# A change to a kernel

A Trainium2 kernel in raw Bass. Each change is traced through the code before it is run; then its result is given, and at the end why.

## The inputs

From the reference program:

~~~python
kernel_name = 'mk_seq_preln_d1_jaxref_r8_2ebc8a'
_drawn_inputs = setup_inputs
def setup_inputs(seed: int=0):
    np.random.seed(seed)
    _w = jnp.asarray
    def _L0_attn_setup():
        import jax, jax.numpy as jnp
        import numpy as np
        HIDDEN = 256
        N_HEADS = 16
        HEAD_DIM = HIDDEN // N_HEADS
        def rotate_half(x):
            x1, x2 = jnp.split(x, 2, axis=-1)
            return jnp.concatenate([-x2, x1], axis=-1)
        key = jax.random.key(seed)
        k0, k1, k2, k3, k4 = jax.random.split(key, 5)
        B, S = (1, 256)
        scale = 1.0 / np.sqrt(HIDDEN)
        return {'hidden_states': jax.random.normal(k0, (B, S, HIDDEN), dtype=jnp.float32), 'Wq': jax.random.normal(k1, (HIDDEN, HIDDEN), dtype=jnp.float32) * scale, 'Wk': jax.random.normal(k2, (HIDDEN, HIDDEN), dtype=jnp.float32) * scale, 'Wv': jax.random.normal(k3, (HIDDEN, HIDDEN), dtype=jnp.float32) * scale, 'Wo': jax.random.normal(k4, (HIDDEN, HIDDEN), dtype=jnp.float32) * scale, 'gate': jnp.zeros((1, N_HEADS, 1, 1), dtype=jnp.float32)}
    _L0_attn_in = _L0_attn_setup()
    def _L0_ffn_setup():
        import jax, jax.numpy as jnp
        import numpy as np
        B, S, D, H = (4, 256, 256, 1024)
        def fwht(x):
            orig_shape = x.shape
            n = orig_shape[-1]
            x = x.reshape(-1, n)
            h = 1
            while h < n:
                xb = x.reshape(-1, n // (2 * h), 2, h)
                a = xb[:, :, 0, :]
                b = xb[:, :, 1, :]
                x = jnp.stack([a + b, a - b], axis=2).reshape(-1, n)
                h *= 2
            scale = jnp.asarray(1.0 / np.sqrt(n), dtype=x.dtype)
            return (x * scale).reshape(orig_shape)
        key = jax.random.key(seed)
        kx, k1, k2, k3 = jax.random.split(key, 4)
        x = jax.random.normal(kx, (B, S, D), dtype=jnp.float32)
        W1 = jax.random.normal(k1, (H, D), dtype=jnp.float32) * (1.0 / np.sqrt(D))
        W2 = jax.random.normal(k2, (D, H), dtype=jnp.float32) * (1.0 / np.sqrt(H))
        W3 = jax.random.normal(k3, (H, D), dtype=jnp.float32) * (1.0 / np.sqrt(D))
        return {'x': x, 'W1': W1, 'W2': W2, 'W3': W3}
    _L0_ffn_in = _L0_ffn_setup()
    _d = {'L0_attn_hidden_states': _L0_attn_in['hidden_states'], 'L0_attn_Wq': _L0_attn_in['Wq'], 'L0_attn_Wk': _L0_attn_in['Wk'], 'L0_attn_Wv': _L0_attn_in['Wv'], 'L0_attn_Wo': _L0_attn_in['Wo'], 'L0_attn_gate': _L0_attn_in['gate'], 'L0_ffn_W1': _L0_ffn_in['W1'], 'L0_ffn_W2': _L0_ffn_in['W2'], 'L0_ffn_W3': _L0_ffn_in['W3']}
    _x0 = _d['L0_attn_hidden_states']
    _d['L0_attn_hidden_states'] = jax.random.normal(jax.random.fold_in(jax.random.key(seed), 1), (4, 256, 256), dtype=_x0.dtype)
    del _x0
    return _d
def setup_inputs(seed=0):
    import zlib
    import numpy as np
    out = dict(_drawn_inputs(seed))
    spreads = {'L0_attn_gate': (0.0, 2.0)}
    factors = {}
    for name, (base, spread) in spreads.items():
        noise = np.random.default_rng([zlib.crc32(name.encode()), seed]).standard_normal(out[name].shape)
        drawn = base * np.exp(spread * noise) if base else spread * noise
        out[name] = jnp.asarray(drawn.astype(out[name].dtype))
    for name, factor in factors.items():
        out[name] = (out[name] * factor).astype(out[name].dtype)
    return out
~~~

## The kernel

This version passes the check below. Parts that the changes do not touch are left out, as marked.

~~~python
from contextlib import ExitStack
import numpy as np
import concourse.bass as bass
from concourse import mybir
F32 = mybir.dt.float32
F32R = mybir.dt.float32r
ALU = mybir.AluOpType
ACT = mybir.ActivationFunctionType
AX = mybir.AxisListType
P = 128
NB, S, D = 4, 256, 256
NH, HD = 16, 16
FF = 1024
TT = S // P
DC = D // P
FC = FF // P
NG = NH // 4
HH = NH // DC
STRIP = 32
VW = HD + 1
MAXROW = 64
EPS = 1e-5
SCALE = HD ** -0.5
C_ID, C_HAD, C_COS, C_SIN, C_MASK = 0, P, 2 * P, 2 * P + S, 2 * P + 2 * S
NCONST = C_MASK + HH
# ... lines 26 to 40 left out
def build(nc, x, wqT, wkT, wvT, woT, gate, w1T, w3T, w2T, const, out):
    with ExitStack() as ctx:
        def sb(name, shape, dt=F32):
            return ctx.enter_context(nc.sbuf_tensor(name, shape, dt))
        def sem(name):
            return ctx.enter_context(nc.semaphore(name))
        def bank(name):
            return ctx.enter_context(nc.psum_tensor(name, [P, 2, 256], F32))
# ... lines 49 to 110 left out
        parts = nc.dram_tensor("parts", [NB, 2, DC, 2, P, S], F32, kind="Internal").ap()
# ... lines 112 to 133 left out
        ROUNDS = range(-1, NB + 1)
        def chunk(b, c):
            return FC * b + c if 0 <= b < NB else None
        def chunk_bank(n):
            return (exp_bank if n % FC in (7, 0, 1, 2) else score_bank)[n % 2]
        def has(b):
            return 0 <= b < NB
        PIECES = (slice(0, 2), slice(2, 3), slice(3, 4))
        NP = len(PIECES)
        LN_ORDER = []
# ... lines 144 to 149 left out
        LN = {key: n for n, key in enumerate(LN_ORDER)}
        def xn_read(n):
            which, b = LN_ORDER[n]
            return (hT_ps if which == 1 else h2T_ps), b + 1
        @block.sync
        def _(sp):
            def xv(ap, b):
                return ap[b].rearrange("(t p) d -> p t d", p=P)
# ... lines 158 to 172 left out
            def write_parts(b, c):
                for half, (t, ready) in enumerate(((part_hi, part_hi_s), (part_lo, part_lo_s))):
                    sp.wait_ge(ready, DC * b + c + 1)
                    sp.dma_start(parts[b, half, c].rearrange("m p n -> p m n"), t[:, c].bitcast(F32)).then_inc(parts_out[c], 16)
            def load_stacks(b, c):
                sp.wait_ge(parts_out[c], 32 * (b + 1))
                if b == 0:
                    sp.wait_ge(stack_zero, 2)
                else:
                    sp.wait_ge(exp_ps, NH * (b - 1) + HH * (c + 1))
                for m, stack, slots in ((0, q_stack, (0, 1, 0)), (1, k_stack, (0, 0, 1))):
                    for s, half in enumerate(slots):
                        sp.dma_start(stack[HD * s:HD * s + HD, HH * c:HH * c + HH, :].bitcast(F32),
                                     parts[b, half, c, m].rearrange("(h d) n -> d h n", d=HD)).then_inc(stack_in[c], 16)
            def load_max(b):
                sp.wait_ge(nm_lo_s, b + 1)
                sp.dma_start(q_stack[MAXROW + 1:MAXROW + 2, :, :].rearrange("o h (t n) -> o (h t) n", t=TT).bitcast(F32),
                             nmT_lo[:].bitcast(F32)).then_inc(maxrow_in, 16)
            def store(b):
                sp.wait_ge(y_s, b + 1)
                sp.dma_start(xv(out, b), xs[:, b]).then_inc(y_out, 16)
# ... lines 194 to 209 left out
        def _(act):
# ... lines 211 to 218 left out
            def evac_hT(b):
                act.wait_ge(hT_ps, b + 1)
                if b >= 1:
                    act.wait_ge(v_ps, b)
                act.activation(hT_hi[:], misc_bank[0][:], ACT.Copy).then_inc(hT_hi_s, 1)
            def split_parts(b, c):
                act.wait_ge(rope_sum, DC * b + c + 1)
                if b >= 1:
                    act.wait_ge(parts_out[c], 32 * b)
                act.activation(part_hi[:, c], roped[:, c], ACT.Copy).then_inc(part_hi_s, 1)
            def evac_v(b):
                act.wait_ge(v_ps, b + 1)
                if b < 2:
                    act.wait_ge(v_const, 4)
                else:
                    act.wait_ge(pv_group, NG * (b - 1))
                act.activation(v_strips[b % 2][:, :, :, 0:HD],
                               misc_bank[0][:].rearrange("p t (h e) -> p t h e", e=HD), ACT.Copy).then_inc(v_sb, 1)
            def exp_elu(b):
                act.wait_ge(neg_s, b + 1)
                act.activation(elu, elu, ACT.Exp).then_inc(elu_s, 1)
            def evac_kfT(b):
                act.wait_ge(kfT_ps, b + 1)
                if b >= 1:
                    act.wait_ge(mem_ps, b)
                act.activation(kfT[:], misc_bank[0][:], ACT.Copy).then_inc(kfT_sb, 1)
            def evac_lin(b, u):
                act.wait_ge(lin_ps, 2 * b + u + 1)
                if b == 0:
                    act.wait_ge(w1_lo_s, 1)
                else:
                    act.wait_ge(comb_s, NP * b)
                act.activation(lin[:, 2 * u:2 * u + 2, :], misc_bank[u][:], ACT.Copy).then_inc(lin_sb, 1)
            def split_max(b):
                act.wait_ge(maxT_ps, b + 1)
                if b >= 1:
                    act.wait_ge(maxrow_in, 32 * b)
                act.activation(nmT_hi[:], pv_bank[0:TT * NH, 0, 0:P], ACT.Copy, scale=-1.0).then_inc(nm_hi_s, 1)
                act.wait_ge(nm_hi_s, b + 1)
                act.dma_start(q_stack[MAXROW:MAXROW + 1, :, :].rearrange("o h (t n) -> o (h t) n", t=TT).bitcast(F32),
                              nmT_hi[:].bitcast(F32)).then_inc(maxrow_in, 16)
            def exp_head(b, h):
                act.wait_ge(exp_ps, NH * b + h + 1)
                if NH * b + h >= 8:
                    act.wait_ge(pv_group, (NH * b + h - 8) // 4 + 1)
                act.activation(prob[:, h % 8], exp_bank[h % 2][:], ACT.Exp, scale=SCALE).then_inc(prob_s, 1)
            def evac_att(b, u):
                gs = PIECES[u]
                act.wait_ge(pv_group, NG * b + gs.stop)
                if b >= 1:
                    act.wait_ge(wo_ps, b)
                src = (pv_bank[:], pv_bank[:, 0:1], misc_bank[1][:, 0:1])[u]
                act.activation(att[:, gs, :], src, ACT.Copy).then_inc(att_sb, 1)
            def evac_h2T(b):
                act.wait_ge(h2T_ps, b + 1)
                if b >= 1:
                    act.wait_ge(up_ps, FC * b)
                act.activation(h2T_hi[:], pv_bank[:], ACT.Copy).then_inc(h2T_hi_s, 1)
            def ffn_tanh(n):
                act.wait_ge(up_ps, n + 1)
                if n == 0:
                    act.wait_ge(w1_lo_s, 1)
                if n >= 3:
                    act.wait_ge(hid_hi_s, n - 2)
                    act.wait_ge(hid_lo_s, n - 2)
                act.activation(ffn_work[n % 3], chunk_bank(n)[:, 0, :], ACT.Tanh, scale=0.5).then_inc(tanh_s, 1)
            def split_hid(n):
                act.wait_ge(hid_s, n + 1)
                if n >= 3:
                    act.wait_ge(down_ps, n - 2)
                act.activation(hid_hi[:, n % 3, :], ffn_work[n % 3], ACT.Copy).then_inc(hid_hi_s, 1)
            def ffn_step(n):
                if n is not None:
                    ffn_tanh(n)
                    if n % FC >= 1:
                        split_hid(n - 1)
            def split_wide(m):
                act.wait_ge(w13_in[m], 16)
                act.activation(w13_hi[:, m], wide_raw[:, m], ACT.Copy).then_inc(w13_hi_s, 1)
            def evac_hadamard(u):
                act.wait_ge(had_ps, u + 1)
                act.activation(w2_raw[:, 2 * u:2 * u + 2, :], exp_bank[u % 2][:], ACT.Copy, scale=1.0 / 64).then_inc(had_sb, 1)
            def split_w2():
                act.wait_ge(fly, 6)
                act.activation(w2_hi[:], w2_b, ACT.Copy).then_inc(w2_hi_s, 1)
            evac_hT(0)
            for m in range(2):
                split_wide(m)
            for r in ROUNDS:
                if has(r + 1):
                    split_parts(r + 1, 0)
                if has(r - 2):
                    ffn_tanh(chunk(r - 2, 7))
                if has(r + 1):
                    split_parts(r + 1, 1)
                if has(r - 2):
                    split_hid(chunk(r - 2, 7))
                if has(r - 1):
                    evac_h2T(r - 1)
                if has(r + 1):
                    evac_v(r + 1)
                if r < 0:
                    evac_hT(1)
                    evac_hadamard(0)
                    evac_hadamard(1)
                    exp_elu(0)
                    evac_hadamard(2)
                    evac_hadamard(3)
                    evac_kfT(0)
                    continue
                ffn_step(chunk(r - 1, 0))
                ffn_step(chunk(r - 1, 1))
                ffn_step(chunk(r - 1, 2))
                if has(r):
                    split_max(r)
                    evac_lin(r, 0)
                    evac_lin(r, 1)
                ffn_step(chunk(r - 1, 3))
                for h in range(NH):
                    if has(r):
                        exp_head(r, h)
                    if h in (2, 6, 12):
                        ffn_step(chunk(r - 1, {2: 4, 6: 5, 12: 6}[h]))
                    if h == 5 and has(r + 1):
                        exp_elu(r + 1)
                    if h == 8 and has(r + 2):
                        evac_hT(r + 2)
                    if h == 11 and has(r):
                        evac_att(r, 0)
                    if h == 14 and has(r - 1):
                        if r == NB:
                            ffn_tanh(chunk(r - 1, 7))
                        split_hid(chunk(r - 1, 6))
                if has(r):
                    evac_att(r, 1)
                if has(r + 1):
                    evac_kfT(r + 1)
                if has(r):
                    evac_att(r, 2)
                if r == 0:
                    split_w2()
            split_hid(chunk(NB - 1, 7))
        @block.gpsimd
        def _(pool):
            pool.memset(mhalf[:], -0.5).then_inc(mhalf_set, 1)
            pool.memset(q_stack[:].bitcast(F32), 0.0).then_inc(stack_zero, 1)
            def ln_power(n):
                if n == 0:
                    pool.wait_ge(mhalf_set, 1)
                pool.wait_ge(ln_ve, n + 1)
                if n >= 1:
                    pool.wait_ge(ln_xn, TT * n)
                pool.tensor_tensor(rstd[:], var_eps[:], mhalf[:], ALU.pow).then_inc(ln_rstd, 1)
            def rope_sums(b, c):
                pool.wait_ge(feat_s, b)
                pool.wait_ge(part_hi_s, DC * b)
                pool.wait_ge(part_lo_s, DC * b)
                pool.wait_ge(rope_prod, 4 * b + 2 * c + 2)
                pool.tensor_tensor(roped[:, c], prod[:, 2 * c], prod[:, 2 * c + 1],
                                   (ALU.subtract, ALU.add)[c]).then_inc(rope_sum, 1)
            def low_parts(b):
                for c in range(DC):
                    pool.wait_ge(part_hi_s, DC * b + c + 1)
                    pool.wait_ge(parts_out[c], 32 * b)
                    pool.tensor_tensor(part_lo[:, c], roped[:, c], part_hi[:, c].bitcast(F32), ALU.subtract).then_inc(part_lo_s, 1)
            def negative_part(b):
                pool.wait_ge(rope_sum, DC * (b + 1))
                pool.tensor_scalar(elu, roped[:], 0.0, None, ALU.min).then_inc(neg_s, 1)
            def hid_low(n):
                if n is None:
                    return
                pool.wait_ge(hid_hi_s, n + 1)
                if n >= 3:
                    pool.wait_ge(down_ps, n - 2)
                pool.tensor_tensor(hid_lo[:, n % 3, :], ffn_work[n % 3], hid_hi[:, n % 3, :].bitcast(F32),
                                   ALU.subtract).then_inc(hid_lo_s, 1)
            def norm_linear(b):
                pool.wait_ge(rden_s, (NP + 1) * b + 1)
                v = lin.rearrange("p g n -> p (g n)")
                pool.tensor_tensor(v, v, rden, ALU.mult).then_inc(norm_lin, 1)
            ln_power(0)
            pool.memset(k_stack[:].bitcast(F32), 0.0).then_inc(k_zero, 1)
            pool.wait_ge(k_zero, 1)
            pool.memset(k_stack[MAXROW:MAXROW + 2].bitcast(F32), 1.0).then_inc(stack_zero, 1)
            pool.wait_ge(stack_zero, 2)
            ln_power(1)
            pool.memset(wo[:], 0.0).then_inc(wo_zero, 1)
            pool.wait_ge(w13_hi_s, 2)
            pool.tensor_tensor(w13_lo[:, 1], wide_raw[:, 1], w13_hi[:, 1].bitcast(F32), ALU.subtract).then_inc(w3_lo_s, 1)
            for r in range(0, NB + 1):
                if has(r + 1):
                    rope_sums(r + 1, 0)
                if has(r - 1):
                    ln_power(LN[(2, r - 1)])
                if has(r + 1):
                    rope_sums(r + 1, 1)
                hid_low(chunk(r - 2, 7))
                if has(r + 1):
                    low_parts(r + 1)
                    negative_part(r + 1)
                hid_low(chunk(r - 1, 0))
                hid_low(chunk(r - 1, 1))
                for c in range(2, FC if r == NB else FC - 1):
                    hid_low(chunk(r - 1, c))
                    if c == 3 and has(r + 2):
                        ln_power(LN[(1, r + 2)])
                    if c == 3 and has(r):
                        norm_linear(r)
                if r == 0:
                    pool.wait_ge(w2_hi_s, 1)
                    pool.tensor_tensor(w2_lo[:], w2_b, w2_hi[:].bitcast(F32), ALU.subtract).then_inc(w2_lo_s, 1)
        @block.vector
        def _(dve):
            def zeros_and_ones():
                for k in range(2):
                    dve.memset(v_strips[k][:], 0.0).then_inc(v_const, 1)
                dve.memset(mem[:], 0.0).then_inc(mem_zero, 1)
                dve.wait_ge(v_const, 2)
                for k in range(2):
                    dve.memset(v_strips[k][:, :, :, HD:VW], 1.0).then_inc(v_const, 1)
            def ln_statistics(n):
                which, b = LN_ORDER[n]
                if which == 1:
                    dve.wait_ge(x_in[b], 16)
                else:
                    dve.wait_ge(x2_s, b + 1)
                if n >= 1:
                    dve.wait_ge(ln_mv, TT * n)
                for tt in range(TT):
                    dve.bn_stats(stats[:, tt, :], xs[:, b, tt, :]).then_inc(ln_stats, 1)
                if n >= 1:
                    dve.wait_ge(ln_xn, TT * n)
                for tt in range(TT):
                    dve.wait_ge(ln_stats, TT * n + tt + 1)
                    dve.bn_aggr(mv[:, tt, :], stats[:, tt, :]).then_inc(ln_mv, 1)
                dve.wait_ge(ln_mv, TT * (n + 1))
                if n >= 1:
                    dve.wait_ge(ln_rstd, n)
                dve.tensor_scalar(var_eps[:], mv[:, :, 1], EPS, None, ALU.add).then_inc(ln_ve, 1)
            def ln_normalise(n):
                which, b = LN_ORDER[n]
                dve.wait_ge(ln_rstd, n + 1)
                if n >= 1:
                    dve.wait_ge(*xn_read(n - 1))
                for tt in range(TT):
                    dve.tensor_scalar(xn[:, tt, :], xs[:, b, tt, :], mv[:, tt, 0:1], rstd[:, tt:tt + 1],
                                      ALU.subtract, ALU.mult).then_inc(ln_xn, 1)
            def low_hT(b):
                dve.wait_ge(hT_hi_s, b + 1)
                dve.tensor_tensor(hT_lo[:], misc_bank[0][:], hT_hi[:].bitcast(F32), ALU.subtract).then_inc(hT_lo_s, 1)
            def low_h2T(b):
                dve.wait_ge(h2T_hi_s, b + 1)
                dve.tensor_tensor(h2T_lo[:], pv_bank[:], h2T_hi[:].bitcast(F32), ALU.subtract).then_inc(h2T_lo_s, 1)
            def row_maxima(b, heads):
                for h in heads:
                    n = NH * b + h
                    dve.wait_ge(score_ps, n + 1)
                    if h == 0 and b >= 1:
                        dve.wait_ge(maxT_ps, b)
                    dve.tensor_reduce(rowmax[:, h, :], score_bank[h % 2][:], AX.X, ALU.max).then_inc(rowmax_s, 1)
            def rope_product(b, k):
                if b == 0:
                    dve.wait_ge(const_in, 16)
                else:
                    dve.wait_ge(rope_sum, 2 * b)
                    dve.wait_ge(feat_s, b)
                dve.wait_ge(qk_ps, 2 * (b + 1))
                c, table = ((0, cos2), (1, sin2), (1, cos2), (0, sin2))[k]
                dve.tensor_tensor(prod[:, k], misc_bank[c][:], table, ALU.mult).then_inc(rope_prod, 1)
            def first_rope_sums():
                for c, op in enumerate((ALU.subtract, ALU.add)):
                    dve.wait_ge(rope_prod, 2 * c + 2)
                    dve.tensor_tensor(roped[:, c], prod[:, 2 * c], prod[:, 2 * c + 1], op).then_inc(rope_sum, 1)
            def first_low_parts():
                for c in range(DC):
                    dve.wait_ge(part_hi_s, c + 1)
                    dve.tensor_tensor(part_lo[:, c], roped[:, c], part_hi[:, c].bitcast(F32), ALU.subtract).then_inc(part_lo_s, 1)
            def first_negative_part():
                dve.wait_ge(rope_sum, DC)
                dve.tensor_scalar(elu, roped[:], 0.0, None, ALU.min).then_inc(neg_s, 1)
            def features(b):
                dve.wait_ge(elu_s, b + 1)
                if b >= 1:
                    dve.wait_ge(lin_ps, 2 * b)
                dve.scalar_tensor_tensor(out=feat[:].rearrange("p c m n -> p (c m n)"),
                                         in0=roped[:].rearrange("p c m n -> p (c m n)"), scalar=1.0,
                                         in1=elu.rearrange("p c m n -> p (c m n)"),
                                         op0=ALU.add, op1=ALU.max).then_inc(feat_s, 1)
            def memory_strips(b):
                dve.wait_ge(mem_ps, b + 1)
                if b == 0:
                    dve.wait_ge(mem_zero, 1)
                else:
                    dve.wait_ge(lin_ps, 2 * b)
                for c in range(DC):
                    dve.tensor_tensor(mem[:, c, :, 0:VW],
                                      misc_bank[0][:, c, 0:HH * VW].rearrange("p (h e) -> p h e", e=VW),
                                      mask, ALU.mult).then_inc(mem_sb, 1)
            def weights(b, use):
                n = (NP + 1) * b + use
                groups = slice(0, NG) if use == 0 else PIECES[use - 1]
                cols = slice(groups.start * S, groups.stop * S)
                blocks = den_cols[:, cols].rearrange("p (k n) -> p k n", n=STRIP)
                if use == 0:
                    dve.wait_ge(lin_sb, 2 * (b + 1))
                    src = lin
                    if b == 0:
                        dve.wait_ge(gate_s, 3)
                        dve.wait_ge(fly, 6)
                        dve.wait_ge(had_ps, 4)
                    else:
                        dve.wait_ge(ginv_s, n)
                        dve.wait_ge(norm_att, NP * b)
                else:
                    dve.wait_ge(att_sb, NP * b + use)
                    src = att[:, groups, :]
                    dve.wait_ge(inv_s, n)
                dve.transpose(den_cols[:, cols], src.rearrange("p g n -> p (g n)")).then_inc(dencol_s, 1)
                dve.wait_ge(dencol_s, n + 1)
                if n >= 1:
                    dve.wait_ge(ginv_s, n)
                dve.reciprocal(inv[:, groups].rearrange("p g k -> p (g k)"), blocks[:, :, HD]).then_inc(inv_s, 1)
                dve.wait_ge(inv_s, n + 1)
                if n >= 1:
                    dve.wait_ge(rden_s, n)
                gw = gate2[:, 1 if use == 0 else 0, groups]
                width = [P, groups.stop - groups.start, S // STRIP]
                dve.tensor_tensor(ginv[:, groups], inv[:, groups], gw.unsqueeze(2).broadcast_to(width), ALU.mult).then_inc(ginv_s, 1)
                dve.wait_ge(ginv_s, n + 1)
                if use > 0:
                    dve.wait_ge(norm_lin, b + 1)
                full = [P, width[1] * width[2], STRIP]
                dve.transpose(rden[:, cols].rearrange("p (k n) -> p k n", n=STRIP),
                              ginv[:, groups].rearrange("p g k -> p (g k)").unsqueeze(2).broadcast_to(full)).then_inc(rden_s, 1)
            def combine(b, u):
                weights(b, u + 1)
                dve.wait_ge(rden_s, (NP + 1) * b + u + 2)
                gs = PIECES[u]
                piece = att[:, gs, :].rearrange("p g n -> p (g n)")
                dve.tensor_tensor(piece, piece, rden[:, gs.start * S:gs.stop * S], ALU.mult).then_inc(norm_att, 1)
                dve.wait_ge(norm_att, NP * b + u + 1)
                dve.wait_ge(norm_lin, b + 1)
                dve.tensor_tensor(piece, piece, lin[:, gs, :].rearrange("p g n -> p (g n)"), ALU.add).then_inc(comb_s, 1)
            def first_residual(b):
                dve.wait_ge(wo_ps, b + 1)
                dve.tensor_tensor(xs[:, b], xs[:, b], pv_bank[:], ALU.add).then_inc(x2_s, 1)
            def low_max(b):
                dve.wait_ge(nm_hi_s, b + 1)
                if b >= 1:
                    dve.wait_ge(maxrow_in, 32 * b)
                dve.scalar_tensor_tensor(out=nmT_lo[:], in0=pv_bank[0:TT * NH, 0, 0:P], scalar=-1.0,
                                         in1=nmT_hi[:].bitcast(F32), op0=ALU.mult, op1=ALU.subtract).then_inc(nm_lo_s, 1)
            def ffn_gate(n):
                if n is None:
                    return
                work = ffn_work[n % 3]
                dve.wait_ge(tanh_s, n + 1)
                dve.scalar_tensor_tensor(out=work, in0=work, scalar=1.0, in1=chunk_bank(n)[:, 0, :],
                                         op0=ALU.add, op1=ALU.mult).then_inc(gated_s, 1)
                dve.wait_ge(gated_s, n + 1)
                dve.tensor_tensor(work, work, chunk_bank(n)[:, 1, :], ALU.mult).then_inc(hid_s, 1)
            def second_residual(b):
                dve.wait_ge(down_ps, FC * (b + 1))
                dve.wait_ge(ln_xn, TT * (LN[(2, b)] + 1))
                dve.tensor_tensor(xs[:, b], xs[:, b], down_bank[:], ALU.add).then_inc(y_s, 1)
            def gate_weights():
                dve.wait_ge(gate_exp, 1)
                dve.tensor_scalar(gsum[:], gexp[:], 1.0, None, ALU.add).then_inc(gate_s, 1)
                dve.wait_ge(gate_s, 1)
                dve.reciprocal(gate2[:, 1], gsum[:]).then_inc(gate_s, 1)
                dve.wait_ge(gate_s, 2)
                dve.tensor_scalar(gate2[:, 0], gate2[:, 1], -1.0, 1.0, ALU.mult, ALU.add).then_inc(gate_s, 1)
            def butterfly(s):
                if s == 0:
                    dve.wait_ge(had_sb, 4)
                    dve.wait_ge(w3_lo_s, 1)
                else:
                    dve.wait_ge(fly, 2 * s)
                src, dst = ((w2_raw, w2_b), (w2_b, w2_raw), (w2_raw, w2_b))[s]
                i, o = (v.rearrange("p (o k i) n -> p o k (i n)", k=2, i=4 >> s) for v in (src, dst))
                for k, op in enumerate((ALU.add, ALU.subtract)):
                    dve.tensor_tensor(o[:, :, k], i[:, :, 0], i[:, :, 1], op).then_inc(fly, 1)
            zeros_and_ones()
            ln_statistics(0)
            ln_normalise(0)
            for m in range(3):
                dve.wait_ge(wqkv_hi_s, m + 1)
                dve.tensor_tensor(wqkv_lo[:, m], wqkv_raw[:, m], wqkv_hi[:, m].bitcast(F32), ALU.subtract).then_inc(wqkv_lo_s, 1)
                if m == 0:
                    low_hT(0)
            ln_statistics(1)
            for k in range(4):
                rope_product(0, k)
            first_rope_sums()
            ln_normalise(1)
            first_low_parts()
            first_negative_part()
            low_hT(1)
            dve.wait_ge(w13_hi_s, 1)
            dve.tensor_tensor(w13_lo[:, 0], wide_raw[:, 0], w13_hi[:, 0].bitcast(F32), ALU.subtract).then_inc(w1_lo_s, 1)
            gate_weights()
            features(0)
            butterfly(0)
            memory_strips(0)
            for r in range(0, NB + 1):
                for h in range(NH):
                    if has(r):
                        row_maxima(r, (h,))
                    if h == 13 and has(r - 2):
                        second_residual(r - 2)
                    if h == 1 and has(r - 1):
                        combine(r - 1, 2)
                    if 3 <= h < 7 and has(r + 1):
                        rope_product(r + 1, h - 3)
                    if h == 4 and has(r - 1):
                        first_residual(r - 1)
                        ln_statistics(LN[(2, r - 1)])
                    if h == 7:
                        ffn_gate(chunk(r - 2, 7))
                    if h == 5 and has(r - 1):
                        ln_normalise(LN[(2, r - 1)])
                    if h == 9 and has(r - 1):
                        low_h2T(r - 1)
                    if h in (12, 14):
                        ffn_gate(chunk(r - 1, h // 2 - 6))
                ffn_gate(chunk(r - 1, 2))
                if has(r):
                    low_max(r)
                    if r == 0:
                        butterfly(1)
                        butterfly(2)
                ffn_gate(chunk(r - 1, 3))
                if has(r):
                    weights(r, 0)
                if has(r + 2):
                    ln_statistics(LN[(1, r + 2)])
                ffn_gate(chunk(r - 1, 4))
                if has(r + 2):
                    ln_normalise(LN[(1, r + 2)])
                if has(r + 1):
                    features(r + 1)
                ffn_gate(chunk(r - 1, 5))
                if has(r + 2):
                    low_hT(r + 2)
                if has(r):
                    combine(r, 0)
                ffn_gate(chunk(r - 1, 6))
                if has(r):
                    combine(r, 1)
                if has(r + 1):
                    memory_strips(r + 1)
            ffn_gate(chunk(NB - 1, 7))
            second_residual(NB - 1)
        @block.tensor
        def _(pe):
            free = {}
            def claim(bank):
                if bank.name in free:
                    pe.wait_ge(*free[bank.name])
                return bank
            def three(out_ap, lhs, rhs, start, stop, **kw):
                pe.matmul(out_ap, lhs[0], rhs[0], start=start, stop=False, **kw)
                pe.matmul(out_ap, lhs[0], rhs[1], start=False, stop=False, **kw)
                return pe.matmul(out_ap, lhs[1], rhs[0], start=False, stop=stop, **kw)
            def transpose_rows(n):
                which, b = LN_ORDER[n]
                done, reader = ((hT_ps, hT_lo_s), (h2T_ps, h2T_lo_s))[which - 1]
                if n == 0:
                    pe.wait_ge(const_in, 16)
                pe.wait_ge(ln_xn, TT * (n + 1))
                bank = claim(misc_bank[0] if which == 1 else pv_bank)
                for c in range(DC):
                    for tt in range(TT):
                        mm = pe.transpose(bank[:, c, tt * P:tt * P + P], xn[:, tt, c * P:c * P + P], ident)
                mm.then_inc(done, 1)
                free[bank.name] = (reader, b + 1)
            def project_qk(b, part):
                if part == 0:
                    pe.wait_ge(hT_hi_s, b + 1)
                    pe.wait_ge(hT_lo_s, b + 1)
                if part < 2 and b == 0:
                    pe.wait_ge(wqkv_hi_s, part + 1)
                    pe.wait_ge(wqkv_lo_s, part + 1)
                c, m = divmod(part, 2)
                bank = claim(misc_bank[c]) if m == 0 else misc_bank[c]
                cols = slice(c * P, c * P + P)
                for k in range(DC):
                    mm = three(bank[:, m, :], (wqkv_hi[:, m, k, cols], wqkv_lo[:, m, k, cols]),
                               (hT_hi[:, k, :], hT_lo[:, k, :]), k == 0, k == DC - 1)
                if m == 1:
                    mm.then_inc(qk_ps, 1)
                free[bank.name] = (rope_prod, 4 * (b + 1))
            def project_v(b, tt):
                if b == 0:
                    pe.wait_ge(wqkv_hi_s, 3)
                    pe.wait_ge(wqkv_lo_s, 3)
                bank = claim(misc_bank[0]) if tt == 0 else misc_bank[0]
                rows = slice(tt * P, tt * P + P)
                for k in range(DC):
                    mm = three(bank[:, tt, :], (hT_hi[:, k, rows], hT_lo[:, k, rows]),
                               (wqkv_hi[:, 2, k, :], wqkv_lo[:, 2, k, :]), k == 0, k == DC - 1)
                if tt == TT - 1:
                    mm.then_inc(v_ps, 1)
                free[bank.name] = (v_sb, b + 1)
            def scores(b, heads):
                for h in heads:
                    if h % HH == 0:
                        pe.wait_ge(stack_in[h // HH], 96 * (b + 1))
                    bank = claim(score_bank[h % 2])
                    for tt in range(TT):
                        mm = pe.matmul(bank[:, tt, :], q_stack[0:MAXROW, h, tt * P:tt * P + P], k_stack[0:MAXROW, h, :],
                                       start=True, stop=True)
                    mm.then_inc(score_ps, 1)
                    free[bank.name] = (rowmax_s, NH * b + h + 1)
            def transpose_max(b):
                pe.wait_ge(rowmax_s, NH * (b + 1))
                bank = claim(pv_bank)
                pe.transpose(bank[0:TT * NH, 0, 0:P], rowmax[:].rearrange("p h t -> p (h t)"), ident).then_inc(maxT_ps, 1)
                free[bank.name] = (nm_lo_s, b + 1)
            def shifted_scores(b, h):
                if h == 0:
                    pe.wait_ge(maxrow_in, 32 * (b + 1))
                bank = claim(exp_bank[h % 2])
                for tt in range(TT):
                    mm = pe.matmul(bank[:, tt, :], k_stack[:, h, tt * P:tt * P + P], q_stack[:, h, :],
                                   start=True, stop=True)
                mm.then_inc(exp_ps, 1)
                free[bank.name] = (prob_s, NH * b + h + 1)
            def product_v(b, g, tt):
                if g == 0 and tt == 0:
                    pe.wait_ge(v_sb, b + 1)
                bank, half = (pv_bank, g % 2) if g < 3 else (misc_bank[1], 0)
                if tt == 0:
                    pe.wait_ge(prob_s, NH * b + 4 * g + 4)
                    if g != 1:
                        claim(bank)
                for j in range(4):
                    h = 4 * g + j
                    mm = pe.matmul(bank[STRIP * j:STRIP * j + STRIP, half, :], v_strips[b % 2][:, tt, h, :],
                                   prob[:, h % 8, tt, :], start=(tt == 0), stop=(tt == TT - 1))
                if tt == TT - 1:
                    mm.then_inc(pv_group, 1)
                free[bank.name] = (att_sb, NP * b + (1, 1, 2, 3)[g])
            def transpose_features(b):
                pe.wait_ge(feat_s, b + 1)
                bank = claim(misc_bank[0])
                for tt in range(TT):
                    for c in range(DC):
                        mm = pe.transpose(bank[:, tt, c * P:c * P + P], feat[:, c, 1, tt * P:tt * P + P], ident)
                mm.then_inc(kfT_ps, 1)
                free[bank.name] = (kfT_sb, b + 1)
            def memory(b):
                pe.wait_ge(kfT_sb, b + 1)
                pe.wait_ge(v_sb, b + 1)
                bank = claim(misc_bank[0])
                for c in range(DC):
                    for tt in range(TT):
                        mm = pe.matmul(bank[:, c, 0:HH * VW], kfT[:, tt, c * P:c * P + P],
                                       v_strips[b % 2][:, tt, HH * c:HH * c + HH, 0:VW],
                                       start=(tt == 0), stop=(tt == TT - 1))
                mm.then_inc(mem_ps, 1)
                free[bank.name] = (mem_sb, 2 * (b + 1))
            def read_memory(b, c):
                pe.wait_ge(mem_sb, 2 * (b + 1))
                bank = claim(misc_bank[c])
                for u in range(2):
                    mm = pe.matmul(bank[:, u, :], mem[:, c, 4 * u:4 * u + 4, :].rearrange("p h e -> p (h e)"),
                                   feat[:, c, 0, :], start=True, stop=True)
                mm.then_inc(lin_ps, 1)
                free[bank.name] = (lin_sb, 2 * b + c + 1)
            def project_out(b, g):
                if g == 0 and b == 0:
                    pe.wait_ge(wo_in, 64)
                pe.wait_ge(comb_s, NP * b + (1, 1, 2, 3)[g])
                bank = claim(pv_bank) if g == 0 else pv_bank
                for tt in range(TT):
                    mm = pe.matmul(bank[:, tt, :], att[:, g, tt * P:tt * P + P], wo[:, g, :],
                                   start=(g == 0 and tt == 0), stop=(g == NG - 1), skip_group_check=True)
                if g == NG - 1:
                    mm.then_inc(wo_ps, 1)
                free[bank.name] = (x2_s, b + 1)
            def ffn_up(n, m):
                if n is None:
                    return
                b, c = divmod(n, FC)
                if m == 0 and c == 0:
                    if b == 0:
                        pe.wait_ge(w13_hi_s, 2)
                        pe.wait_ge(w1_lo_s, 1)
                        pe.wait_ge(w3_lo_s, 1)
                    pe.wait_ge(h2T_hi_s, b + 1)
                    pe.wait_ge(h2T_lo_s, b + 1)
                bank = claim(chunk_bank(n)) if m == 0 else chunk_bank(n)
                cols = slice(c * P, c * P + P)
                for k in range(DC):
                    mm = three(bank[:, m, :], (w13_hi[:, m, k, cols], w13_lo[:, m, k, cols]),
                               (h2T_hi[:, k, :], h2T_lo[:, k, :]), k == 0, k == DC - 1)
                if m == 1:
                    mm.then_inc(up_ps, 1)
                free[bank.name] = (hid_s, n + 1)
            def ffn_down(n):
                if n is None:
                    return
                b, c = divmod(n, FC)
                if n == 0:
                    pe.wait_ge(w2_hi_s, 1)
                    pe.wait_ge(w2_lo_s, 1)
                pe.wait_ge(hid_hi_s, n + 1)
                pe.wait_ge(hid_lo_s, n + 1)
                bank = claim(down_bank) if c == 0 else down_bank
                for tt in range(TT):
                    rows = slice(tt * P, tt * P + P)
                    mm = three(bank[:, tt, :], (hid_hi[:, n % 3, rows], hid_lo[:, n % 3, rows]),
                               (w2_hi[:, c, :], w2_lo[:, c, :]), c == 0 and tt == 0, c == FC - 1,
                               skip_group_check=True)
                mm.then_inc(down_ps, 1)
                free[bank.name] = (y_s, b + 1)
            def hadamard(u):
                if u == 0:
                    pe.wait_ge(w2_in, 16)
                bank = claim(exp_bank[u % 2])
                for k in range(2):
                    mm = pe.matmul(bank[:, k, :], had, w2_raw[:, 2 * u + k, :], start=True, stop=True)
                mm.then_inc(had_ps, 1)
                free[bank.name] = (had_sb, u + 1)
            UP_AT = ((),) * 10 + ((0,), (1,), (2,), (3,), (4,), (5,))
            UP_IN_EXP = {0: (4, 0), 1: (4, 1), 3: (5, 0), 4: (5, 1), 8: (6, 0), 11: (6, 1)}
            DOWN_IN_EXP = {2: 2, 7: 3, 12: 4}
            transpose_rows(0)
            for part in range(4):
                project_qk(0, part)
            for tt in range(TT):
                project_v(0, tt)
            transpose_rows(1)
            for u in range(4):
                hadamard(u)
            transpose_features(0)
            memory(0)
            for r in range(0, NB + 1):
                for h in range(NH):
                    if has(r):
                        scores(r, (h,))
                    if h < 4 and has(r + 1):
                        project_qk(r + 1, h)
                    if 1 <= h < 5 and has(r - 1):
                        project_out(r - 1, h - 1)
                    if h in (9, 10) and has(r + 1):
                        project_v(r + 1, h - 9)
                    if h == 8 and has(r - 1):
                        transpose_rows(LN[(2, r - 1)])
                    if h in (5, 6):
                        ffn_up(chunk(r - 2, 7), h - 5)
                    if h == 11:
                        ffn_down(chunk(r - 2, 7))
                    for i in UP_AT[h]:
                        ffn_up(chunk(r - 1, i // 2), i % 2)
                if has(r):
                    transpose_max(r)
                    read_memory(r, 0)
                ffn_down(chunk(r - 1, 0))
                if has(r):
                    read_memory(r, 1)
                for m in range(2):
                    ffn_up(chunk(r - 1, 3), m)
                ffn_down(chunk(r - 1, 1))
                for h in range(NH):
                    if has(r):
                        shifted_scores(r, h)
                    if h in UP_IN_EXP:
                        c, m = UP_IN_EXP[h]
                        ffn_up(chunk(r - 1, c), m)
                    if has(r) and h >= 5 and h % 4 in (1, 2):
                        product_v(r, h // 4 - 1, h % 4 - 1)
                    if h == 7 and has(r + 2):
                        transpose_rows(LN[(1, r + 2)])
                    if h in DOWN_IN_EXP:
                        ffn_down(chunk(r - 1, DOWN_IN_EXP[h]))
                if r == NB:
                    for m in range(2):
                        ffn_up(chunk(r - 1, 7), m)
                if has(r + 1):
                    transpose_features(r + 1)
                ffn_down(chunk(r - 1, 5))
                if has(r):
                    for tt in range(TT):
                        product_v(r, NG - 1, tt)
                if has(r + 1):
                    memory(r + 1)
                ffn_down(chunk(r - 1, 6))
            ffn_down(chunk(NB - 1, 7))
def kernel(L0_attn_hidden_states, L0_attn_Wq, L0_attn_Wk, L0_attn_Wv, L0_attn_Wo, L0_attn_gate,
           L0_ffn_W1, L0_ffn_W2, L0_ffn_W3):
    import concourse.bacc as bacc
    from concourse.bass_utils import run_bass_kernel_spmd
    def turned(w):
        return np.ascontiguousarray(np.asarray(w).T)
    gates = np.ascontiguousarray(np.repeat(np.asarray(L0_attn_gate).reshape(NG, 4).T, STRIP, axis=0))
    arrays = {
        "x": np.ascontiguousarray(L0_attn_hidden_states),
        "wqT": turned(L0_attn_Wq), "wkT": turned(L0_attn_Wk), "wvT": turned(L0_attn_Wv), "woT": turned(L0_attn_Wo),
        "gate": gates,
        "w1T": turned(L0_ffn_W1), "w3T": turned(L0_ffn_W3), "w2T": turned(L0_ffn_W2),
        "const": shape_constants(),
    }
    nc = bacc.Bacc("TRN2", target_bir_lowering=False, num_devices=1)
    aps = [nc.dram_tensor(f"in_{n}", a.shape, F32, kind="ExternalInput").ap() for n, a in arrays.items()]
    out = nc.dram_tensor("out_y", (NB, S, D), F32, kind="ExternalOutput").ap()
    build(nc, *aps, out)
    r = run_bass_kernel_spmd(nc, [{f"in_{n}": a for n, a in arrays.items()}], core_ids=[0])
    return r.results[0]["out_y"]
~~~

## The check

Each version is built for the chip and then run in the instruction-level simulator with its race detector on. The run must end, and the outputs must be finite and agree with the reference within bounds. A version can fail by a data race, a semaphore race, a deadlock, NaN or inf, wrong values, a read of memory that it has not written, or a refusal by the build. The simulator fills memory that was never written with NaN and refuses most reads of bytes that still belong to an earlier tile.

## Change 1, to the kernel above

~~~diff
--- before.py
+++ after.py
@@ -328,9 +328,10 @@
                     continue
                 ffn_step(chunk(r - 1, 0))
                 ffn_step(chunk(r - 1, 1))
+                if has(r):
+                    split_max(r)
                 ffn_step(chunk(r - 1, 2))
                 if has(r):
-                    split_max(r)
                     evac_lin(r, 0)
                     evac_lin(r, 1)
                 ffn_step(chunk(r - 1, 3))
@@ -620,12 +621,11 @@
             features(0)
             butterfly(0)
             memory_strips(0)
+            row_maxima(0, (0, 1))
             for r in range(0, NB + 1):
                 for h in range(NH):
-                    if has(r):
+                    if has(r) and h >= 2:
                         row_maxima(r, (h,))
-                    if h == 13 and has(r - 2):
-                        second_residual(r - 2)
                     if h == 1 and has(r - 1):
                         combine(r - 1, 2)
                     if 3 <= h < 7 and has(r + 1):
@@ -639,22 +639,26 @@
                         ln_normalise(LN[(2, r - 1)])
                     if h == 9 and has(r - 1):
                         low_h2T(r - 1)
-                    if h in (12, 14):
-                        ffn_gate(chunk(r - 1, h // 2 - 6))
+                    if h == 13:
+                        ffn_gate(chunk(r - 1, 0))
+                if has(r):
+                    low_max(r)
+                ffn_gate(chunk(r - 1, 1))
                 ffn_gate(chunk(r - 1, 2))
-                if has(r):
-                    low_max(r)
-                    if r == 0:
-                        butterfly(1)
-                        butterfly(2)
-                ffn_gate(chunk(r - 1, 3))
-                if has(r):
-                    weights(r, 0)
+                if has(r - 2):
+                    second_residual(r - 2)
                 if has(r + 2):
                     ln_statistics(LN[(1, r + 2)])
-                ffn_gate(chunk(r - 1, 4))
+                ffn_gate(chunk(r - 1, 3))
+                if r == 0:
+                    butterfly(1)
                 if has(r + 2):
                     ln_normalise(LN[(1, r + 2)])
+                if r == 0:
+                    butterfly(2)
+                if has(r):
+                    weights(r, 0)
+                ffn_gate(chunk(r - 1, 4))
                 if has(r + 1):
                     features(r + 1)
                 ffn_gate(chunk(r - 1, 5))
@@ -666,6 +670,7 @@
                 if has(r):
                     combine(r, 1)
                 if has(r + 1):
+                    row_maxima(r + 1, (0, 1))
                     memory_strips(r + 1)
             ffn_gate(chunk(NB - 1, 7))
             second_residual(NB - 1)
@@ -854,9 +859,10 @@
                 hadamard(u)
             transpose_features(0)
             memory(0)
+            scores(0, (0, 1))
             for r in range(0, NB + 1):
                 for h in range(NH):
-                    if has(r):
+                    if has(r) and h >= 2:
                         scores(r, (h,))
                     if h < 4 and has(r + 1):
                         project_qk(r + 1, h)
@@ -875,11 +881,10 @@
                 if has(r):
                     transpose_max(r)
                     read_memory(r, 0)
-                ffn_down(chunk(r - 1, 0))
-                if has(r):
                     read_memory(r, 1)
                 for m in range(2):
                     ffn_up(chunk(r - 1, 3), m)
+                ffn_down(chunk(r - 1, 0))
                 ffn_down(chunk(r - 1, 1))
                 for h in range(NH):
                     if has(r):
@@ -899,6 +904,8 @@
                 if has(r + 1):
                     transpose_features(r + 1)
                 ffn_down(chunk(r - 1, 5))
+                if has(r + 1):
+                    scores(r + 1, (0, 1))
                 if has(r):
                     for tt in range(TT):
                         product_v(r, NG - 1, tt)
~~~

### Trace

1. The hunks in order.
   - ACT: `split_max(r)` moves from after `ffn_step` of chunk 2 to before it (pv_bank, nmT_hi, nm_hi_s, maxrow_in).
   - DVE: `row_maxima(0, (0, 1))` runs before the loop, and heads 0 and 1 leave the head loop (score_bank, rowmax, rowmax_s).
   - DVE: `second_residual(r - 2)` leaves h == 13 and goes after gate 2 (down_bank, xs, y_s).
   - DVE: gate 0 moves from h == 12 to h == 13. Gate 1 moves from h == 14 to after `low_max`. `weights(r, 0)` and butterflies 1 and 2 move later, and LN statistics move before gate 3.
   - DVE: `row_maxima(r + 1, (0, 1))` runs before `memory_strips(r + 1)`.
   - PE: `scores(0, (0, 1))` runs before the loop. `read_memory(r, 1)` and both halves of chunk 3 precede `ffn_down` of chunk 0. `scores(r + 1, (0, 1))` runs before group 3 of `product_v`.

2. ACT `split_max`. The order is now tanh 0, tanh 1, `split_hid` 0, `split_max`, tanh 2, `split_hid` 1. Can `split_max` wait for something behind it? It needs `maxT_ps >= b + 1`. PE reaches `transpose_max` after the ups of chunks 0, 1 and 2. Chunk 2 sits in exp_bank[0] and claims `(hid_s, n + 1)` of chunk 0, which comes from DVE gate 0 at h == 13. That gate follows `row_maxima(r, (13,))`, whose scores PE issued before its h == 14 step. `split_hid` 0 needs the same gate. `transpose_max` then needs rowmax of head 15, with no further gate before it on DVE. The chain ends.

3. DVE after the head loop. `low_max` waits `nm_hi_s`, which needs only the chain above. Gate 1 then finds `tanh_s` already raised. `split_hid` 1 on ACT lies after tanh 2, and gate 2 needs tanh 2. Tanh 2 waits for `up_ps` and for `hid_hi_s` and `hid_lo_s` at n - 2, which covers chunk 7 of two rounds back; that chunk's gate stands at h == 7. No edge points forward, so this stretch advances.

4. `second_residual(r - 2)`, for example r = 2, batch 0. It waits `down_ps >= 8`, which is `ffn_down` of chunk 7 on PE at h == 11. The next writer of down_bank is `ffn_down` of chunk 0 of batch 1, and its claim waits `(y_s, 1)`. Does DVE need that `ffn_down` first? Gates 1 and 2 and `low_max` do not. PE issues `transpose_max`, both `read_memory` calls and the ups of chunk 3 before blocking there. The store of batch 0 waits `y_s >= 1`. The sync program's order is left out, but a store ahead of `load_max(r)` would still finish, since nothing before the residual on DVE needs `load_max(r)`. xs of batch 0 has no other later reader. At r = 4 the same waits apply, with batch 2.

5. PE `read_memory(r, 1)` moved ahead. It claims misc_bank[1], last recorded as `rope_prod 4 * (b + 1)` for batch r + 1, whose products DVE makes at h 3 to 6. At r = 3 there is no next batch, so the record is `att_sb` of group 3 of batch 2, consumed before `combine(2, 2)` at h == 1. Chunk 3 claims score_bank[1] against rowmax of head 15. Both claims are already reachable, so no stall arises.

6. Order around `ln_normalise` and `weights`. Pool runs `hid_low` 3, `ln_power` of (1, r + 2), `norm_linear(r)`, `hid_low` 4. DVE runs statistics, gate 3, `ln_normalise`, `weights(r, 0)`, gate 4. `ln_normalise` waits for `ln_power`, which waits for `split_hid` 3, inside `ffn_step` 4 on ACT at h == 2. That needs up 4 at exp steps 0 and 1, hence `shifted_scores` 0 and 1. Their banks are freed by `hid_s` of chunks 2 and 1, and their row by `maxrow_in`; gates 1 and 2 and `low_max`, which these need, all come earlier on DVE. `ffn_down` 0 and 1 on PE before them need `hid_lo_s` 0 and 1, which pool makes before. Tanh 3 needs chunk 0's hi and lo. `norm_linear` waits `rden_s` from `weights`, now behind `ln_normalise`, and `ln_normalise` does not need `norm_linear`. `weights` needs `lin_sb`, raised before tanh 3. No cycle appears.

7. Downstream of `weights`. Gate 4 feeds `split_hid` 4 at ACT h == 6 and the bank of up 6. By then PE has run up 5 at exp steps 3 and 4, which needs gate 3. `evac_hT(r + 2)` at ACT h == 8 needs the transpose at PE h == 7, after `ln_normalise`. Nothing here requires a DVE item behind the one that waits.

8. Butterflies in round 0. Butterfly 1 waits `fly >= 2` and butterfly 2 waits `fly >= 4`. `weights(0, 0)` follows both and waits `fly >= 6`. `split_w2` on ACT waits `fly >= 6`. The aliases of w2_raw, w2_b and lin are in left-out lines. Does the delay expose them to a new overlap? In round 0, ACT's `evac_lin` and `exp_head` of heads 0 to 7 never waited for butterflies 1 or 2, so that overlap was already possible; DVE writes den_cols and rden only after them, as before. The LN calls placed between touch xs, stats, mv and xn under their own waits.

9. Early scores of r + 1. `scores(r + 1, (0, 1))` waits `stack_in[0] >= 96 * (r + 2)`. `load_stacks(r + 1, 0)` waits `exp_ps >= 16 * r + 8`, reached before this point on PE; part c = 1 needs 16 * r + 16, also reached. The stack parts come from split and low parts early in round r. The bank claims are `hid_s` of chunk 6 for score_bank[0] and of chunk 5 for score_bank[1]. Gate 6 on DVE follows `combine(r, 0)`, which needs groups 0 and 1 of `product_v`, issued by exp step 10. Group 3, now behind the scores, is needed only by `combine(r, 2)` in the next round and by `evac_att(r, 2)`. No cycle.

10. Does any other tile land in score_bank before row_maxima reads it? Chunks 3 to 6 use score_bank, and their last up is at exp step 11, before the early scores. Chunk 7 maps to exp_bank[1]. The next score_bank user is `scores(r + 1, (2,))`, claiming `rowmax_s` of head 0. The banks stay owned.

11. DVE `row_maxima(r + 1, (0, 1))`. It waits `score_ps` and, at head 0, `maxT_ps >= r + 1`, so rowmax of round r has been transposed. `combine(r, 1)` before it needs `att_sb` of piece 1, from group 2 at exp steps 13 and 14. `memory_strips(r + 1)` behind it needs `memory` on PE, after the early scores, which do not need the strips. `rowmax_s` still counts 16 per batch in head order. For r = 3 and r = 4, `has(r + 1)` drops both sides; for batch 0 the prologue calls match one for one.

12. Stack reuse and semaphores. Stacks of batch b + 1 load only after `exp_ps` counts that PE raises after passing `stack_in` for b, so 96 * (b + 1) cannot be met by later increments. `load_max` writes rows 64 and 65, whereas scores read rows below 64. `split_max(b)` waits `maxrow_in >= 32 * b`, and ACT has already passed all `exp_head` calls of the previous batch. This closes too.

13. Final weighing. The riskiest access is the early write of score_bank[0] while gate 6 may still read it; `claim(score_bank[h % 2])` with `(hid_s, n + 1)` closes it. The later residual is closed by the `y_s` claim on down_bank. The left-out sync order and aliases are the remaining doubt. The forecast is a pass.

Verdict before the run: it passes the check (chance of passing: 90 in 100).

### Result

The version passed the check.

## Why change 1 passed

A near version deadlocked:

~~~text
DeadlockException: Deadlock detected!
simulate(): machine quiescent with 8 timeline(s) still parked — deadlock:
  Core 0: ACT waits for DVE, DVE waits for ACT.
  Core 0: ACT is stuck at I-320 (Activation, kernel.py:289): hid_s (Sem184) is 1 and must be >= 2. DVE I-1261 (TensorTensor, kernel.py:579) would add 1, but comes 3 instructions after I-1256, where DVE is stuck; 30 more instructions would add to it.
  Core 0: DVE is stuck at I-1256 (EventSemaphore, just before kernel.py:569): nm_hi_s (Sem165) is 1 and must be >= 2. ACT I-323 (Activation, kernel.py:256) would add 1, but comes 2 instructions after I-320, where ACT is stuck; 2 more instructions would add to it.
[cut]
~~~

From that version to this one:

~~~diff
--- before.py
+++ after.py
@@ -329,7 +329,8 @@
                 ffn_step(chunk(r - 1, 0))
                 ffn_step(chunk(r - 1, 1))
+                if has(r):
+                    split_max(r)
                 ffn_step(chunk(r - 1, 2))
                 if has(r):
-                    split_max(r)
                     evac_lin(r, 0)
                     evac_lin(r, 1)
~~~

The change moves gate 1 on DVE behind `low_max(r)`, and this is where it could most easily have deadlocked. `low_max` waits for `nm_hi_s`, which `split_max` raises on ACT. ACT's `ffn_step` of chunk 2 contains `split_hid` of chunk 1, which waits for `hid_s` from gate 1. So `split_max(r)` must come before that `ffn_step`, and the moved line `split_max(r)` puts it there.

The near version keeps `split_max` after it. In round 1, ACT I-320 needs `hid_s` 2, which gate 1 would raise (DVE I-1261). That instruction lies behind `low_max(1)`, stuck at I-1256 on `nm_hi_s` 2. ACT I-323, in `split_max(1)`, would raise it, but comes two instructions after I-320. The instruction names and counts are from the message; that both engines work in order is from the Trainium skill's PSUM page.

In the passing version ACT runs tanh 0, tanh 1, `split_hid` 0, `split_max`. Of the DVE gates, `split_hid` 0 needs only gate 0, which stands at h == 13, before `low_max`. `transpose_max` needs row maxima and the ups of chunks 0 to 2, and up 2's bank claim also needs only gate 0. In the kernel before the change, gates 0 and 1 at h == 12 and 14 both preceded `low_max`, which protected the later `split_max`.

The trace in hindsight. The forecast was right. Steps 2 and 3 decided it: they set `split_max` ahead of tanh 2 and `split_hid` 1, and gate 1 behind `low_max`. They never state the cycle that this order averts, and step 13 names a different access as riskiest.

Step 12 is false in "`load_max` writes rows 64 and 65": `load_max` writes only `MAXROW + 1`, row 65; row 64 is written by the DMA in `split_max`, issued from ACT. The conclusion about rows below 64 stands.

Step 9 is false in "is needed only by": `exp_head` of heads 4 to 7 of batch r + 1 waits `pv_group` 4 * r + 4, which group 3 of batch r raises, and so does `evac_v(r + 2)`. Both run in the next round, after PE has issued group 3, so its "No cycle" stands.

Steps 4 and 8 rested partly on left-out lines: the sync order and the aliases of w2_raw, w2_b and lin. The simulator pass settles both doubts for this run; nothing is settled for a chip.

To carry over. When a consumer is moved behind a wait on one in-order queue, list what the other engine must pass before it raises that semaphore; here `split_hid` 1 must not stand ahead of `split_max` once gate 1 stands behind `low_max`.
